# A change to a kernel

A Trainium2 kernel in raw Bass. Each change is traced through the code before it is run; then its result is given, and at the end why.

## The inputs

From the reference program:

~~~python
kernel_name = 'mk_gnn_ffn_d1_gnn_r8_6375b1'
~~~

The reference program's inputs, by name, type and shape:

~~~text
x: float32 [1250, 512]
src: int32 [21250]
dst: int32 [21250]
edge_weight: float32 [21250]
L0_gnn_alpha: float32 [1]
L0_gnn_beta: float32 [1]
L0_gnn_sigma: float32 [1]
L0_ffn_W_ih: float32 [4, 2048, 512]
L0_ffn_W_hh: float32 [4, 2048, 512]
L0_ffn_b_ih: float32 [4, 2048]
L0_ffn_b_hh: float32 [4, 2048]
L0_ffn_W_sel: float32 [4, 1536]
L0_ffn_b_sel: float32 [4]
~~~

## The kernel

This version passes the check below.

~~~python
import concourse.bass as bass
from concourse import mybir
from contextlib import ExitStack
def gnn_then_selected_lstm(
    nc: bass.Bass,
    x: bass.AP,
    src_main: bass.AP,
    src_tail: bass.AP,
    dst_main: bass.AP,
    dst_tail: bass.AP,
    ew_main: bass.AP,
    ew_tail: bass.AP,
    scalars: bass.AP,
    w_ih: bass.AP,
    w_hh: bass.AP,
    b_ih: bass.AP,
    b_hh: bass.AP,
    w_sel_state: bass.AP,
    w_sel_x: bass.AP,
    out: bass.AP,
):
    f32, f16, i32, u32 = mybir.dt.float32, mybir.dt.float16, mybir.dt.int32, mybir.dt.uint32
    ALU, ACT, AX = mybir.AluOpType, mybir.ActivationFunctionType, mybir.AxisListType
    P = 128
    N, D = x.shape
    RT = -(-N // P)
    NP = RT * P
    LAST = N - (RT - 1) * P
    KC = D // P
    S = w_sel_x.shape[2]
    G = 4
    SUB = D // P
    EC = src_main.shape[1]
    ET = src_tail.shape[0]
    ECP = -(-(EC + 1) // 2) * 2
    NN = NP * NP
    CW = NN // P + 1
    ITERS = 10
    COLS = [(c, min(512, NP - c)) for c in range(0, NP, 512)]
    TB = 250
    TBN = N // TB
    TG = 25
    NBLK = N // TG
    EPS = 1e-5
    A, B = 11, 13
    GATE_SCALE = float(2 ** (A + B + 1))
    W_COLS = S * KC * 4 * D
    adj = [nc.dram_tensor(f"adjacency_{b}", (P * CW,), f32, kind="Internal").ap() for b in range(2)]
    gx_dram = nc.dram_tensor("gate_inputs", (S, P, N, G * SUB), f32, kind="Internal").ap()
    lx_dram = nc.dram_tensor("logit_inputs", (NP, S), f32, kind="Internal").ap()
    pick_dram = nc.dram_tensor("guessed_sets", (NP,), i32, kind="Internal").ap()
    x1_dram = nc.dram_tensor("x1_rows", (NP, D), f32, kind="Internal").ap()
    ctx = ExitStack()
    with ctx:
        def sb(name, shape, dt, where=ctx):
            return where.enter_context(nc.sbuf_tensor(name, shape, dt))
        def sem(name):
            return ctx.enter_context(nc.semaphore(name))
        ident = sb("ident", [P, P], f32)
        ones = sb("ones", [P, P], f32)
        xT = sb("xT", [P, KC, NP], f32)
        scal = sb("scal", [1, 3 + S], f32)
        scal_b = sb("scal_b", [P, 3 + S], f32)
        ab = sb("ab", [P, 4], f32)
        stats = sb("stats", [P, RT, 6], f32)
        mv = sb("mv", [P, RT, 2], f32)
        rstd = sb("rstd", [P, RT], f32)
        square = sb("square", [P, RT], f32)
        root = sb("root", [P, RT], f32)
        newton = sb("newton", [P, RT], f32)
        ramp = sb("ramp", [P, S], f32)
        biases = sb("biases", [P, S * G * SUB], f32)
        bias2 = sb("bias2", [P, S * G * SUB], f32)
        wselx = sb("wselx", [P, KC, S], f32)
        wsel = sb("wsel", [P, S, 2 * SUB], f32)
        lx_t = sb("lx_t", [P, RT, S], f32)
        lx_w = sb("lx_w", [P, RT, S], f32)
        lx_m = sb("lx_m", [P, RT], f32)
        pick_t = sb("pick_t", [P, RT], i32)
        with ExitStack() as graph:
            X = sb("X", [P, RT, D], f32, graph)
            O0 = sb("O0", [P, RT, D], f32, graph)
            O1 = sb("O1", [P, RT, D], f32, graph)
            Adj = sb("Adj", [P, RT, NP], f32, graph)
            Adj1 = sb("Adj1", [P, CW], f32, graph)
            sim = sb("sim", [P, 2, NP], f32, graph)
            not_ident = sb("not_ident", [P, P], f32, graph)
            below = sb("below", [P, P], f32, graph)
            src_i = sb("src_i", [P, ECP], i32, graph)
            dst_i = sb("dst_i", [P, ECP], i32, graph)
            src_f = sb("src_f", [P, ECP], f32, graph)
            dst_f = sb("dst_f", [P, ECP], f32, graph)
            ew = sb("ew", [P, ECP], f32, graph)
            key = sb("key", [P, ECP], f32, graph)
            to_dump = sb("to_dump", [P, ECP], f32, graph)
            dump_i = sb("dump_i", [P, 1], i32, graph)
            dump_f = sb("dump_f", [P, 1], f32, graph)
            kdiag = sb("kdiag", [P, 2, P], f32, graph)
            same = sb("same", [P, 2, P], f32, graph)
            junk = sb("junk", [P, 2, P], f32, graph)
            earlier = sb("earlier", [P, 2], f32, graph)
            shift = sb("shift", [P, 2], f32, graph)
            total = sb("total", [P, 2, 1], f32, graph)
            where_ = sb("where_", [P, 2, 1], u32, graph)
            sumsq = sb("sumsq", [P, RT], f32, graph)
            den = sb("den", [P, RT], f32, graph)
            adn = sb("adn", [P, RT], f32, graph)
            bdn = sb("bdn", [P, RT], f32, graph)
        XB = Adj1[:, 0:RT * D].rearrange("p (t d) -> p t d", t=RT)
        WH = sb("WH", [P, S * KC, 2, 4, D], f16)
        with ExitStack() as project:
            wst = sb("wst", [P, 2, 2, D], f32, project)
            wih = sb("wih", [P, G, KC, D], f32, project)
            gstage = sb("gstage", [P, TB, G * SUB], f32, project)
        gateT = sb("gateT", [P, G * SUB, 33], f32)
        gates = sb("gates", [P, G * SUB], f32)
        acts = sb("acts", [P, G * SUB + SUB], f32)
        cprod = sb("cprod", [P, 2 * SUB], f32)
        osig = sb("osig", [P, SUB], f32)
        tanc = sb("tanc", [P, SUB], f32)
        hfull = sb("hfull", [P, SUB], f32)
        hparts = sb("hparts", [P, SUB, 17], f16)
        lprod = sb("lprod", [P, S, 2 * SUB + 1], f32)
        lpart = sb("lpart", [P, S], f32)
        lmax = sb("lmax", [1, 1], f32)
        lmark = sb("lmark", [1, S], f32)
        pick = sb("pick", [1, 1], i32)
        hist = xT
        gblk = sb("gblk", [P, 2, S, TG, G * SUB], f32)
        lx_row = sb("lx_row", [1, NP, S], f32)
        pick_row = sb("pick_row", [1, NP], i32)
        x1_t = sb("x1_t", [P, 2, D], f32)
        out_t = sb("out_t", [P, 2, D], f32)
        ps = ctx.enter_context(nc.psum_tensor("ps", [P, 8, 512], f32))
        gate_ps = ps[:, 0, :]
        logit_ps = ps[0:1, 1, 0:S]
        seal_ps = ps[0:1, 2, 0:1]
        x_in = sem("x_in")
        square_ready = sem("square_ready")
        root_ready = sem("root_ready")
        edges_in = sem("edges_in")
        adj_zeroed = sem("adj_zeroed")
        places_free = [sem(f"places_free{b}") for b in range(2)]
        small_in = sem("small_in")
        zero_set = sem("zero_set")
        consts = sem("consts")
        masks = sem("masks")
        v = sem("v")
        a = sem("a")
        scal_mm = sem("scal_mm")
        ab_ready = sem("ab_ready")
        xn_ready = sem("xn_ready")
        trans_mm = sem("trans_mm")
        trans_out = sem("trans_out")
        edge_ready = sem("edge_ready")
        kd_ready = [sem(f"kd_ready{b}") for b in range(2)]
        kr_ready = [sem(f"kr_ready{b}") for b in range(2)]
        same_ready = [sem(f"same_ready{b}") for b in range(2)]
        earlier_ready = [sem(f"earlier_ready{b}") for b in range(2)]
        shift_ready = [sem(f"shift_ready{b}") for b in range(2)]
        total_mm = [sem(f"total_mm{b}") for b in range(2)]
        edge_out = [sem(f"edge_out{b}") for b in range(2)]
        places_ready = [sem(f"places_ready{b}") for b in range(2)]
        prop_ready = sem("prop_ready")
        scattered = [sem(f"scattered{b}") for b in range(2)]
        adj_in = sem("adj_in")
        adj_sum = sem("adj_sum")
        sim_mm = sem("sim_mm")
        sim_masked = sem("sim_masked")
        sim_exp = sem("sim_exp")
        adj_ready = sem("adj_ready")
        deg_mm = sem("deg_mm")
        prop_mm = sem("prop_mm")
        o_part = sem("o_part")
        o_ready = sem("o_ready")
        x1_ready = sem("x1_ready")
        x1_out = sem("x1_out")
        y_ready = sem("y_ready")
        lx_mm = sem("lx_mm")
        lx_ready = sem("lx_ready")
        lx_out = sem("lx_out")
        graph_free = sem("graph_free")
        wih_in = [sem(f"wih_in{g}") for g in range(G)]
        proj_mm = sem("proj_mm")
        proj_out = sem("proj_out")
        gx_stored = sem("gx_stored")
        whh_in = [sem(f"whh_in{b}") for b in range(2)]
        whh_scaled = [sem(f"whh_scaled{b}") for b in range(2)]
        whh_high = [sem(f"whh_high{b}") for b in range(2)]
        whh_low = [sem(f"whh_low{b}") for b in range(2)]
        rows_in = sem("rows_in")
        gblk_in = [sem(f"gblk_in{b}") for b in range(2)]
        gblk_used = [sem(f"gblk_used{b}") for b in range(2)]
        lx0_set = sem("lx0_set")
        lx_next = sem("lx_next")
        hist_free = sem("hist_free")
        h_ready = sem("h_ready")
        lpart_ready = sem("lpart_ready")
        logits_mm = sem("logits_mm")
        lmax_ready = sem("lmax_ready")
        lmark_ready = sem("lmark_ready")
        pick_ready = sem("pick_ready")
        scatter_seen = sem("scatter_seen")
        pick_seen = sem("pick_seen")
        gates_mm = sem("gates_mm")
        turned = sem("turned")
        gx_set = sem("gx_set")
        gates_ready = sem("gates_ready")
        acts_ready = sem("acts_ready")
        cprod_ready = sem("cprod_ready")
        osig_ready = sem("osig_ready")
        c_ready = sem("c_ready")
        tanc_ready = sem("tanc_ready")
        h_high = sem("h_high")
        h_full = sem("h_full")
        lprod_c = sem("lprod_c")
        lprod_h = sem("lprod_h")
        x1_back = [sem(f"x1_back{b}") for b in range(2)]
        out_mm = sem("out_mm")
        out_sum = sem("out_sum")
        out_done = [sem(f"out_done{b}") for b in range(2)]
        EIT = ECP // 2
        NCH = len(COLS)
        TQ = [(q, min(4, RT - q)) for q in range(0, RT, 4)]
        NTQ = KC * len(TQ)
        block = ctx.enter_context(nc.Block())
        @block.sync
        def _(sp):
            sp.wait_ge(zero_set, 1)
            sp.dma_start(X[:, 0:RT - 1, :], x[0:(RT - 1) * P, :].rearrange("(t p) d -> p t d", p=P)).then_inc(x_in, 16)
            sp.dma_start(X[0:LAST, RT - 1, :], x[(RT - 1) * P:N, :]).then_inc(x_in, 16)
            sp.wait_ge(zero_set, 2)
            for b in range(2):
                sp.dma_start(adj[b].rearrange("(p n) -> p n", p=P), Adj1[:, :]).then_inc(adj_zeroed, 16)
            for b in range(2):
                sp.wait_ge(scattered[b], 16 * EIT)
            sp.dma_start(Adj[:, :, :], adj[0][0:NN].rearrange("(t p n) -> p t n", p=P, n=NP)).then_inc(adj_in, 16)
            sp.dma_start(Adj1[:, 0:RT * NP].rearrange("p (t n) -> p t n", t=RT),
                         adj[1][0:NN].rearrange("(t p n) -> p t n", p=P, n=NP)).then_inc(adj_in, 16)
            sp.wait_ge(x1_ready, 1)
            sp.dma_start(x1_dram.rearrange("(t p) d -> p t d", p=P), X[:, :, :]).then_inc(x1_out, 16)
            sp.wait_ge(lx_ready, 1)
            sp.dma_start(lx_dram.rearrange("(t p) s -> p t s", p=P), lx_t[:, :, :]).then_inc(lx_out, 16)
            sp.dma_start(pick_dram.rearrange("(t p) -> p t", p=P), pick_t[:, :], allow_slow_non_contiguous=True).then_inc(lx_out, 16)
            sp.wait_ge(x1_out, 16)
            sp.wait_ge(graph_free, 1)
            for g in range(G):
                sp.dma_start(wih[:, g, :, :].rearrange("p k n -> p (k n)"), w_ih[:, 0, g, :]).then_inc(wih_in[g], 16)
            def store(s, tb):
                sp.wait_ge(proj_out, sp.snap((s * TBN + tb + 1) * (G * SUB) + 8))
                sp.dma_start(gx_dram[bass.ds(s, 1), :, bass.ds(tb * TB, TB), :].rearrange("a p t c -> p (a t c)"),
                             gstage[:, :, :].rearrange("p t c -> p (t c)")).then_inc(gx_stored, 16)
            with sp.Fori(0, S - 1) as s:
                with sp.Fori(0, TBN - 1) as tb:
                    store(s, tb)
                for g in range(G):
                    sp.wait_ge(proj_mm, sp.snap((s * TBN + TBN - 1) * (G * SUB) + (g + 1) * SUB))
                    sp.dma_start(wih[:, g, :, :].rearrange("p k n -> p (k n)"),
                                 w_ih[:, bass.ds(s + 1, 1), g, :].rearrange("p a n -> p (a n)")).then_inc(wih_in[g], 16)
                store(s, TBN - 1)
            with sp.Fori(0, TBN) as tb:
                store(S - 1, tb)
            sp.wait_ge(gx_stored, 16 * (S * TBN + 1))
            sp.wait_ge(lx_out, 32)
            for b in range(2):
                sp.wait_ge(whh_low[b], S * KC + 1)
            sp.dma_start(lx_row[0:1, :, :], lx_dram.rearrange("(a t) s -> a t s", a=1)).then_inc(rows_in, 16)
            sp.dma_start(pick_row[0:1, :], pick_dram.rearrange("(a t) -> a t", a=1)).then_inc(rows_in, 16)
            def load_block(t0, b):
                sp.dma_start(gblk[:, b, :, :, :].rearrange("p s t c -> p s (t c)"),
                             gx_dram[:, :, bass.ds(t0, TG), :].rearrange("s p t c -> p s (t c)")).then_inc(gblk_in[b], 16)
            for b in range(2):
                load_block(b * TG, b)
            with sp.Fori(1, NBLK // 2) as i:
                n = sp.snap(i)
                for b in range(2):
                    sp.wait_ge(gblk_used[b], n)
                    load_block(i * (2 * TG) + b * TG, b)
            for t in range(RT):
                b = t % 2
                if t >= 2:
                    sp.wait_ge(out_sum, SUB * (t - 1))
                sp.dma_start(x1_t[:, b, :], x1_dram[t * P:(t + 1) * P, :]).then_inc(x1_back[b], 16)
            for b in range(2):
                sp.wait_ge(out_done[b], 16 * (RT // 2))
        @block.gpsimd
        def _(pool):
            pool.wait_ge(consts, 1)
            pool.affine_select(out=below[:, :], in_=ones[:, :], compare_op=ALU.is_gt, fill=0.0, base=0,
                               pattern=[[-1, P]], channel_multiplier=1).then_inc(masks, 1)
            pool.affine_select(out=not_ident[:, :], in_=ones[:, :], compare_op=ALU.not_equal, fill=0.0, base=0,
                               pattern=[[-1, P]], channel_multiplier=1).then_inc(masks, 1)
            pool.wait_ge(consts, 2)
            pool.affine_select(out=ident[:, :], in_=ident[:, :], compare_op=ALU.not_equal, fill=1.0, base=0,
                               pattern=[[-1, P]], channel_multiplier=1).then_inc(masks, 1)
            pool.iota(dump_i[:, :], pattern=[[0, 1]], base=NN, channel_multiplier=1).then_inc(masks, 1)
            last_word = pool.alloc_register("last_word")
            pool.reg_mov(last_word, P * CW - 1)
            pool.wait_ge(adj_zeroed, 32)
            for b in range(2):
                pool.sem_inc(places_free[b], 1)
            with pool.Fori(0, EIT) as i:
                n = pool.snap(i + 1)
                n16 = pool.snap(i * 16 + 16)
                for b in range(2):
                    pool.wait_ge(places_ready[b], n)
                    pool.wait_ge(edge_out[b], n)
                    pool.sem_inc(scatter_seen, 1)
                    pool.indirect_dma_start(
                        out=adj[b].rearrange("(n a) -> n a", a=1),
                        out_offset=bass.IndirectOffsetOnAxis(ap=where_[:, b, :], axis=0),
                        in_=total[:, b, :], in_offset=None, compute_op=ALU.add,
                        bounds_check=last_word, oob_is_err=True).then_inc(scattered[b], 16)
                for b in range(2):
                    pool.wait_ge(scattered[b], n16)
                    pool.sem_inc(places_free[b], 1)
            for b in range(2):
                pool.sem_inc(whh_low[b], 1)
            with pool.Fori(0, S * KC) as i:
                n = pool.snap(i + 1)
                for b in range(2):
                    pool.wait_ge(whh_high[b], n)
                    pool.tensor_tensor(WH[:, bass.ds(i, 1), 1, 2 * b:2 * b + 2, :].rearrange("p a j n -> p (a j n)"),
                                       wst[:, b, :, :].rearrange("p j n -> p (j n)"),
                                       WH[:, bass.ds(i, 1), 0, 2 * b:2 * b + 2, :].rearrange("p a j n -> p (a j n)"),
                                       ALU.subtract).then_inc(whh_low[b], 1)
            pool.wait_ge(rows_in, 32)
            pool.wait_ge(lx_ready, 2)
            pool.tensor_copy(lprod[0:1, :, 2 * SUB], lx_row[0:1, 0, :]).then_inc(lx0_set, 1)
            with pool.Fori(0, N) as t:
                n = pool.snap(t + 1)
                pool.wait_ge(lpart_ready, n)
                pool.tensor_copy(lprod[0:1, :, 2 * SUB:2 * SUB + 1].rearrange("a s c -> a (s c)"),
                                 lx_row[0:1, bass.ds(t + 1, 1), :].rearrange("a t s -> a (t s)")).then_inc(lx_next, 1)
                pool.wait_ge(h_full, n)
                pool.tensor_copy(hist[:, :, bass.ds(t, 1)].rearrange("p s t -> p (s t)"), hfull[:, :]).then_inc(hist_free, 1)
        @block.scalar
        def _(act):
            chain = [0]
            def link(ins):
                chain[0] += 1
                ins.then_inc(a, 1)
                act.wait_ge(a, chain[0])
            act.dma_start(scal[:, :], scalars).then_inc(small_in, 16)
            act.dma_start(biases[:, :], b_ih).then_inc(small_in, 16)
            act.dma_start(bias2[:, :], b_hh).then_inc(small_in, 16)
            act.dma_start(wselx[:, :, :], w_sel_x).then_inc(small_in, 16)
            act.dma_start(wsel[:, :, :], w_sel_state).then_inc(small_in, 16)
            act.wait_ge(edge_ready, 1)
            for tile, main, tail in ((src_i, src_main, src_tail), (dst_i, dst_main, dst_tail), (ew, ew_main, ew_tail)):
                act.dma_start(tile[:, 0:EC], main).then_inc(edges_in, 16)
                act.dma_start(tile[0:ET, EC:EC + 1], tail).then_inc(edges_in, 16)
            act.wait_ge(scal_mm, 2)
            act.activation(ab[:, 0:2], scal_b[:, 0:2], ACT.Exp).then_inc(ab_ready, 1)
            act.activation(ab[:, 2:3], scal_b[:, 2:3], ACT.Exp, scale=-2.0).then_inc(ab_ready, 1)
            def take_root(n):
                act.wait_ge(square_ready, n)
                act.activation(root[:, :], square[:, :], ACT.Sqrt).then_inc(root_ready, 1)
            take_root(1)
            take_root(2)
            def evacuate_transposes(first):
                for k in range(KC):
                    for q, (r0, m) in enumerate(TQ):
                        i = first + k * len(TQ) + q
                        act.wait_ge(trans_mm, i + 1)
                        act.activation(xT[:, k, r0 * P:(r0 + m) * P], ps[:, i % 8, 0:m * P], ACT.Copy).then_inc(trans_out, 1)
            evacuate_transposes(0)
            act.wait_ge(ab_ready, 3)
            for r in range(RT):
                for c, (c0, m) in enumerate(COLS):
                    act.wait_ge(sim_mm, NCH * r + c + 1)
                    if c0 <= r * P < c0 + m:
                        act.wait_ge(sim_masked, r + 1)
                    if r >= 2:
                        act.wait_ge(adj_ready, r - 1)
                    act.activation(sim[:, r % 2, c0:c0 + m], ps[:, 2 + 3 * (r % 2) + c, 0:m], ACT.Exp,
                                   scale=ab[:, 3:4]).then_inc(sim_exp, 1)
            take_root(3)
            evacuate_transposes(NTQ)
            act.wait_ge(x1_out, 16)
            act.wait_ge(graph_free, 1)
            w_v = w_hh.rearrange("p (c b n) -> p c b n", c=S * KC, b=2)
            with act.Fori(0, S * KC) as i:
                n = act.snap(i + 1)
                n2 = act.snap(i * 2 + 2)
                n16 = act.snap(i * 16 + 16)
                for b in range(2):
                    act.wait_ge(whh_low[b], n)
                    act.dma_start(wst[:, b, :, :].rearrange("p j n -> p (j n)"),
                                  w_v[:, bass.ds(i, 1), b, :].rearrange("p a n -> p (a n)")).then_inc(whh_in[b], 16)
                for b in range(2):
                    act.wait_ge(whh_in[b], n16)
                    act.activation(wst[:, b, :, 0:3 * P], wst[:, b, :, 0:3 * P], ACT.Copy, scale=float(2 ** (A - 1))).then_inc(whh_scaled[b], 1)
                    act.activation(wst[:, b, :, 3 * P:D], wst[:, b, :, 3 * P:D], ACT.Copy, scale=float(2 ** A)).then_inc(whh_scaled[b], 1)
                for b in range(2):
                    act.wait_ge(whh_scaled[b], n2)
                    act.activation(WH[:, bass.ds(i, 1), 0, 2 * b:2 * b + 2, :].rearrange("p a j n -> p (a j n)"),
                                   wst[:, b, :, :].rearrange("p j n -> p (j n)"), ACT.Copy).then_inc(whh_high[b], 1)
            act.activation(root[:, :], square[:, :], ACT.Tanh)
            with act.Fori(0, NBLK // 2) as i:
                nb = act.snap(i * 16 + 16)
                for b in range(2):
                    act.wait_ge(gblk_in[b], nb)
                    with act.Fori(0, TG) as tl:
                        n = act.snap(i * (2 * TG) + tl + (b * TG + 1))
                        act.wait_ge(pick_ready, n)
                        act.sem_inc(pick_seen, 1)
                        r = act.value_load(pick[0:1, 0:1], min_val=1, max_val=S)
                        act.activation(gateT[:, :, 32:33].rearrange("p c a -> p (c a)"),
                                       gblk[:, b, bass.ds(r - 1, 1), bass.ds(tl, 1), :].rearrange("p s t c -> p (s t c)"),
                                       ACT.Copy).then_inc(gx_set, 1)
                        act.wait_ge(gates_ready, n)
                        act.activation(acts[:, 0:G * SUB], gates[:, :], ACT.Tanh, scale=1.0 / GATE_SCALE).then_inc(acts_ready, 1)
                        act.wait_ge(c_ready, n)
                        act.activation(tanc[:, :], acts[:, G * SUB:G * SUB + SUB], ACT.Tanh, scale=0.5).then_inc(tanc_ready, 1)
                    act.sem_inc(gblk_used[b], 1)
            for t in range(RT):
                b = t % 2
                rows = P if t < RT - 1 else LAST
                act.wait_ge(out_sum, SUB * (t + 1))
                act.dma_start(out[t * P:t * P + rows, :], out_t[0:rows, b, :]).then_inc(out_done[b], 16)
        @block.vector
        def _(dve):
            chain = [0]
            def link(ins):
                chain[0] += 1
                ins.then_inc(v, 1)
                dve.wait_ge(v, chain[0])
            dve.memset(X[:, RT - 1, :], 0.0).then_inc(zero_set, 1)
            dve.memset(Adj1[:, :], 0.0).then_inc(zero_set, 1)
            dve.memset(ones[:, :], 1.0).then_inc(consts, 1)
            dve.memset(ident[:, :], 0.0).then_inc(consts, 1)
            dve.memset(src_i[:, :], 0)
            dve.memset(dst_i[:, :], 0)
            dve.memset(ew[:, :], 0.0).then_inc(edge_ready, 1)
            for s in range(S):
                link(dve.memset(ramp[:, s:s + 1], float(S - s)))
            dve.wait_ge(scal_mm, 1)
            dve.tensor_copy(scal_b[:, :], ps[:, 7, 0:3 + S]).then_inc(scal_mm, 1)
            dve.wait_ge(ab_ready, 2)
            dve.tensor_scalar(ab[:, 3:4], ab[:, 2:3], 0.25, None, ALU.mult).then_inc(ab_ready, 1)
            roots = [0]
            def inverse_root(to):
                roots[0] += 1
                dve.sem_inc(square_ready, 1)
                dve.wait_ge(root_ready, roots[0])
                link(dve.reciprocal(to[:, :], root[:, :]))
                link(dve.tensor_tensor(newton[:, :], to[:, :], to[:, :], ALU.mult))
                link(dve.tensor_tensor(newton[:, :], newton[:, :], square[:, :], ALU.mult))
                link(dve.tensor_scalar(newton[:, :], newton[:, :], -0.5, 1.5, ALU.mult, ALU.add))
                link(dve.tensor_tensor(to[:, :], to[:, :], newton[:, :], ALU.mult))
            def layernorm_stats():
                for r in range(RT):
                    dve.bn_stats(stats[:, r, :], X[:, r, :]).then_inc(v, 1)
                    chain[0] += 1
                dve.wait_ge(v, chain[0])
                for r in range(RT):
                    dve.bn_aggr(mv[:, r, :], stats[:, r, :]).then_inc(v, 1)
                    chain[0] += 1
                dve.wait_ge(v, chain[0])
                link(dve.tensor_scalar(square[:, :], mv[:, :, 1], EPS, None, ALU.add))
                inverse_root(rstd)
            dve.wait_ge(x_in, 32)
            layernorm_stats()
            for r in range(RT):
                link(dve.tensor_scalar(O0[:, r, :], X[:, r, :], mv[:, r, 0:1], rstd[:, r:r + 1], ALU.subtract, ALU.mult))
                link(dve.scalar_tensor_tensor(out=O1[:, r, :], in0=O0[:, r, :], scalar=1.0, in1=O0[:, r, :],
                                              op0=ALU.mult, op1=ALU.mult, accum_out=sumsq[:, r:r + 1]))
            link(dve.tensor_scalar(square[:, :], sumsq[:, :], 1e-12, None, ALU.max))
            inverse_root(sumsq)
            for r in range(RT):
                dve.tensor_scalar(O1[:, r, :], O0[:, r, :], sumsq[:, r:r + 1], None, ALU.mult).then_inc(xn_ready, 1)
            dve.wait_ge(masks, 4)
            link(dve.tensor_copy(dump_f[:, :], dump_i[:, :]))
            dve.wait_ge(edges_in, 16 * 6)
            link(dve.tensor_copy(src_f[:, :], src_i[:, :]))
            link(dve.tensor_copy(dst_f[:, :], dst_i[:, :]))
            for c in range(EC, ECP):
                link(dve.tensor_copy(key[:, c:c + 1], dump_f[:, :]))
            link(dve.scalar_tensor_tensor(out=key[:, 0:EC], in0=dst_f[:, 0:EC], scalar=float(NP), in1=src_f[:, 0:EC],
                                          op0=ALU.mult, op1=ALU.add))
            link(dve.scalar_tensor_tensor(out=key[0:ET, EC:EC + 1], in0=dst_f[0:ET, EC:EC + 1], scalar=float(NP),
                                          in1=src_f[0:ET, EC:EC + 1], op0=ALU.mult, op1=ALU.add))
            link(dve.tensor_scalar(to_dump[:, :], key[:, :], dump_f[:, 0:1], -1.0, ALU.subtract, ALU.mult))
            with dve.Fori(0, EIT) as i:
                n = dve.snap(i + 1)
                kcol = [key[:, bass.ds(i * 2 + b, 1)] for b in range(2)]
                dcol = [to_dump[:, bass.ds(i * 2 + b, 1)] for b in range(2)]
                for b in range(2):
                    dve.tensor_scalar(kdiag[:, b, :], ident[:, :], kcol[b], None, ALU.mult).then_inc(kd_ready[b], 1)
                for b in range(2):
                    dve.wait_ge(kr_ready[b], n)
                    dve.tensor_scalar(same[:, b, :], ps[:, 2 * b, 0:P], kcol[b], None, ALU.is_equal).then_inc(same_ready[b], 1)
                    dve.scalar_tensor_tensor(out=junk[:, b, :], in0=ps[:, 2 * b, 0:P], scalar=kcol[b], in1=below[:, :],
                                             op0=ALU.is_equal, op1=ALU.mult, accum_out=earlier[:, b:b + 1]).then_inc(earlier_ready[b], 1)
                for b in range(2):
                    dve.wait_ge(earlier_ready[b], n)
                    dve.scalar_tensor_tensor(out=shift[:, b:b + 1], in0=earlier[:, b:b + 1], scalar=1.0, in1=dcol[b],
                                             op0=ALU.min, op1=ALU.mult).then_inc(shift_ready[b], 1)
                for b in range(2):
                    dve.wait_ge(shift_ready[b], n)
                    dve.wait_ge(places_free[b], n)
                    dve.tensor_tensor(where_[:, b, :], shift[:, b:b + 1], kcol[b], ALU.add).then_inc(places_ready[b], 1)
                    dve.wait_ge(total_mm[b], n)
                    dve.tensor_copy(total[:, b, :], ps[:, 2 * b + 1, 0:1]).then_inc(edge_out[b], 1)
            dve.wait_ge(adj_in, 32)
            for r in range(RT):
                dve.tensor_tensor(Adj[:, r, :], Adj[:, r, :], Adj1[:, r * NP:(r + 1) * NP], ALU.add).then_inc(adj_sum, 1)
            for r in range(RT):
                c = r // 4
                q = r * P - COLS[c][0]
                dve.wait_ge(sim_mm, NCH * r + c + 1)
                blk = ps[:, 2 + 3 * (r % 2) + c, q:q + P]
                dve.tensor_tensor(blk, blk, not_ident[:, :], ALU.mult).then_inc(sim_masked, 1)
                dve.wait_ge(adj_sum, r + 1)
                dve.wait_ge(sim_exp, NCH * (r + 1))
                dve.tensor_tensor(Adj[:, r, :], Adj[:, r, :], sim[:, r % 2, :], ALU.mult).then_inc(adj_ready, 1)
            dve.wait_ge(deg_mm, 1)
            link(dve.tensor_scalar(den[:, :], ps[:, 0, 0:RT], ab[:, 0:1], ab[:, 1:2], ALU.mult, ALU.add))
            link(dve.tensor_scalar(den[:, :], den[:, :], ab[:, 0:1], None, ALU.add))
            link(dve.reciprocal(den[:, :], den[:, :]))
            link(dve.tensor_scalar(adn[:, :], den[:, :], ab[:, 0:1], None, ALU.mult))
            link(dve.tensor_scalar(bdn[:, :], den[:, :], ab[:, 1:2], None, ALU.mult))
            for r in range(RT):
                link(dve.tensor_scalar(XB[:, r, :], O0[:, r, :], bdn[:, r:r + 1], None, ALU.mult))
            dve.sem_inc(prop_ready, 1)
            with dve.Fori(0, ITERS // 2) as i:
                for half, (old, new) in enumerate(((O0, O1), (O1, O0))):
                    for r in range(RT):
                        dve.scalar_tensor_tensor(out=new[:, r, :], in0=old[:, r, :], scalar=adn[:, r:r + 1], in1=XB[:, r, :],
                                                 op0=ALU.mult, op1=ALU.add).then_inc(o_part, 1)
                    for r in range(RT):
                        n = dve.snap(i * (2 * RT) + (half * RT + r + 1))
                        dve.wait_ge(o_part, n)
                        dve.wait_ge(prop_mm, n)
                        dve.scalar_tensor_tensor(out=new[:, r, :], in0=ps[:, r % 8, :], scalar=adn[:, r:r + 1], in1=new[:, r, :],
                                                 op0=ALU.mult, op1=ALU.add).then_inc(o_ready, 1)
                    dve.wait_ge(o_ready, n)
            dve.wait_ge(o_ready, ITERS * RT)
            for r in range(RT):
                link(dve.tensor_tensor(X[:, r, :], X[:, r, :], O0[:, r, :], ALU.add))
            dve.sem_inc(x1_ready, 1)
            layernorm_stats()
            for r in range(RT):
                dve.tensor_scalar(O1[:, r, :], X[:, r, :], mv[:, r, 0:1], rstd[:, r:r + 1], ALU.subtract, ALU.mult).then_inc(y_ready, 1)
            dve.wait_ge(small_in, 16 * 5)
            dve.wait_ge(lx_mm, 1)
            bsel = scal_b[:, 3:3 + S].rearrange("p (a s) -> p a s", a=1).broadcast_to([P, RT, S])
            link(dve.tensor_tensor(lx_t[:, :, :], ps[:, 0, 0:RT * S].rearrange("p (t s) -> p t s", s=S), bsel, ALU.add))
            link(dve.memset(lx_t[0:1, 0, :], 0.0))
            link(dve.memset(lx_t[0:1, 0, 0:1], 1.0))
            link(dve.tensor_reduce(lx_m[:, :], lx_t[:, :, :], AX.X, ALU.max))
            link(dve.tensor_tensor(lx_w[:, :, :], lx_t[:, :, :], lx_m[:, :].rearrange("p (t a) -> p t a", a=1).broadcast_to([P, RT, S]), ALU.is_ge))
            link(dve.tensor_tensor(lx_w[:, :, :], lx_w[:, :, :], ramp[:, :].rearrange("p (a s) -> p a s", a=1).broadcast_to([P, RT, S]), ALU.mult))
            dve.tensor_reduce(pick_t[:, :], lx_w[:, :, :], AX.X, ALU.max).then_inc(lx_ready, 1)
            link(dve.tensor_tensor(biases[:, :], biases[:, :], bias2[:, :], ALU.add))
            bv = biases[:, :].rearrange("p (s g c) -> p s g c", s=S, g=G)
            link(dve.tensor_scalar(bv[:, :, 0:3, :], bv[:, :, 0:3, :], GATE_SCALE / 2, None, ALU.mult))
            link(dve.tensor_scalar(bv[:, :, 3:4, :], bv[:, :, 3:4, :], GATE_SCALE, None, ALU.mult))
            link(dve.tensor_scalar(wsel[:, :, 0:SUB], wsel[:, :, 0:SUB], 0.5, None, ALU.mult))
            link(dve.tensor_scalar(wsel[:, :, SUB:2 * SUB], wsel[:, :, SUB:2 * SUB], float(2.0 ** -(B + 1)), None, ALU.mult))
            dve.wait_ge(graph_free, 1)
            dve.wait_ge(x1_out, 16)
            dve.sem_inc(proj_out, 8)
            dve.sem_inc(gx_stored, 16)
            with dve.Fori(0, S) as s:
                with dve.Fori(0, TBN) as tb:
                    stored = dve.snap((s * TBN + tb) * 16 + 16)
                    for c in range(G * SUB):
                        if c == 0:
                            dve.wait_ge(gx_stored, stored)
                        dve.wait_ge(proj_mm, dve.snap((s * TBN + tb) * (G * SUB) + (c + 1)))
                        dve.tensor_scalar(gstage[:, :, c], ps[:, c % 8, 0:TB], GATE_SCALE if c // SUB == 3 else GATE_SCALE / 2,
                                          biases[:, bass.ds(s * (G * SUB) + c, 1)], ALU.mult, ALU.add).then_inc(proj_out, 1)
            for b in range(2):
                dve.wait_ge(whh_low[b], S * KC + 1)
            dve.wait_ge(gx_stored, 16 * (S * TBN + 1))
            dve.wait_ge(proj_mm, S * TBN * G * SUB)
            dve.wait_ge(proj_out, S * TBN * G * SUB + 8)
            link(dve.memset(gateT[:, :, :], 0.0))
            link(dve.memset(gate_ps, 0.0))
            link(dve.memset(acts[:, G * SUB:G * SUB + SUB], 0.0))
            link(dve.memset(lprod[:, :, :], 0.0))
            dve.sem_inc(lx_ready, 1)
            dve.memset(hparts[:, :, :], 0.0).then_inc(h_ready, 1)
            dve.sem_inc(hist_free, 1)
            dve.wait_ge(lx0_set, 1)
            dve.tensor_reduce(lpart[:, :], lprod[:, :, :], AX.X, ALU.add).then_inc(lpart_ready, 1)
            def choose(n):
                dve.wait_ge(logits_mm, n)
                dve.tensor_reduce(lmax[:, :], logit_ps, AX.X, ALU.max).then_inc(lmax_ready, 1)
                dve.wait_ge(lmax_ready, n)
                dve.scalar_tensor_tensor(out=lmark[:, :], in0=logit_ps, scalar=lmax[:, 0:1], in1=ramp[0:1, :],
                                         op0=ALU.is_ge, op1=ALU.mult).then_inc(lmark_ready, 1)
                dve.wait_ge(lmark_ready, n)
                dve.tensor_reduce(pick[:, :], lmark[:, :], AX.X, ALU.max).then_inc(pick_ready, 1)
            def cell(n):
                dve.wait_ge(gates_mm, n)
                dve.transpose(gateT[:, :, 0:32], gate_ps.rearrange("p (c q) -> p c q", q=32)).then_inc(turned, 1)
                dve.wait_ge(turned, n)
                dve.wait_ge(gx_set, n)
                dve.tensor_reduce(gates[:, :], gateT[:, :, 0:33:16], AX.X, ALU.add).then_inc(gates_ready, 1)
                dve.wait_ge(acts_ready, n)
                dve.scalar_tensor_tensor(out=cprod[:, :], in0=acts[:, 0:2 * SUB], scalar=1.0, in1=acts[:, 3 * SUB:5 * SUB],
                                         op0=ALU.add, op1=ALU.mult).then_inc(cprod_ready, 1)
                dve.tensor_scalar(osig[:, :], acts[:, 2 * SUB:3 * SUB], 1.0, float(2 ** B), ALU.add, ALU.mult).then_inc(osig_ready, 1)
                dve.wait_ge(cprod_ready, n)
                dve.scalar_tensor_tensor(out=acts[:, 4 * SUB:5 * SUB], in0=cprod[:, SUB:2 * SUB], scalar=0.5, in1=cprod[:, 0:SUB],
                                         op0=ALU.mult, op1=ALU.add).then_inc(c_ready, 1)
                dve.wait_ge(c_ready, n)
                dve.tensor_tensor(lprod[:, :, 0:SUB], acts[:, 4 * SUB:5 * SUB].rearrange("p (a c) -> p a c", a=1).broadcast_to([P, S, SUB]),
                                  wsel[:, :, 0:SUB], ALU.mult).then_inc(lprod_c, 1)
                dve.wait_ge(osig_ready, n)
                dve.wait_ge(tanc_ready, n)
                dve.tensor_tensor(hparts[:, :, 0], osig[:, :], tanc[:, :], ALU.mult).then_inc(h_high, 1)
                dve.wait_ge(hist_free, n)
                dve.tensor_tensor(hfull[:, :], osig[:, :], tanc[:, :], ALU.mult).then_inc(h_full, 1)
                dve.wait_ge(h_high, n)
                dve.wait_ge(h_full, n)
                dve.tensor_tensor(hparts[:, :, 16], hfull[:, :], hparts[:, :, 0], ALU.subtract).then_inc(h_ready, 1)
            def logit_parts(n):
                dve.tensor_tensor(lprod[:, :, SUB:2 * SUB], hfull[:, :].rearrange("p (a c) -> p a c", a=1).broadcast_to([P, S, SUB]),
                                  wsel[:, :, SUB:2 * SUB], ALU.mult).then_inc(lprod_h, 1)
                dve.wait_ge(lprod_c, n)
                dve.wait_ge(lprod_h, n)
                dve.wait_ge(lx_next, n)
                dve.tensor_reduce(lpart[:, :], lprod[:, :, :], AX.X, ALU.add).then_inc(lpart_ready, 1)
            choose(1)
            with dve.Fori(0, N - 1) as t:
                n = dve.snap(t + 1)
                after = dve.snap(t + 2)
                cell(n)
                logit_parts(n)
                choose(after)
            cell(N)
            for t in range(RT):
                b = t % 2
                rows = P if t < RT - 1 else LAST
                if t >= 2:
                    dve.wait_ge(out_done[b], 16 * (t // 2))
                dve.wait_ge(x1_back[b], 16 * (t // 2 + 1))
                dve.wait_ge(out_mm, t + 1)
                x1_v = x1_t[0:rows, b, :].rearrange("p (j s q) -> p s j q", j=4, s=SUB)
                out_v = out_t[0:rows, b, :].rearrange("p (j s q) -> p s j q", j=4, s=SUB)
                for s in range(SUB):
                    dve.scalar_tensor_tensor(out=out_v[:, s, :, :],
                                             in0=ps[0:rows, 2 + b, s * P:(s + 1) * P].rearrange("p (j q) -> p j q", j=4),
                                             scalar=float(2.0 ** -(B + 1)), in1=x1_v[:, s, :, :],
                                             op0=ALU.mult, op1=ALU.add).then_inc(out_sum, 1)
        @block.tensor
        def _(pe):
            pe.wait_ge(consts, 1)
            pe.wait_ge(small_in, 16 * 5)
            nc.tensor.matmul(ps[:, 7, 0:3 + S], ones[0:1, :], scal[0:1, :], start=True, stop=True).then_inc(scal_mm, 1)
            pe.wait_ge(masks, 4)
            pe.wait_ge(scal_mm, 2)
            def transposes(src, first, ready, want):
                for k in range(KC):
                    for q, (r0, m) in enumerate(TQ):
                        i = first + k * len(TQ) + q
                        if i >= 8:
                            pe.wait_ge(trans_out, i - 7)
                        for r in range(r0, r0 + m):
                            if k == 0:
                                pe.wait_ge(ready, r + 1)
                            last = nc.tensor.transpose(ps[:, i % 8, (r - r0) * P:(r - r0 + 1) * P],
                                                       src[:, r, k * P:(k + 1) * P], ident[:, :])
                        last.then_inc(trans_mm, 1)
            transposes(O1, 0, xn_ready, 0)
            pe.wait_ge(trans_out, NTQ)
            with pe.Fori(0, EIT) as i:
                n = pe.snap(i + 1)
                for b in range(2):
                    pe.wait_ge(kd_ready[b], n)
                    nc.tensor.matmul(ps[:, 2 * b, 0:P], ones[:, :], kdiag[:, b, :], start=True, stop=True).then_inc(kr_ready[b], 1)
                for b in range(2):
                    pe.wait_ge(same_ready[b], n)
                    nc.tensor.matmul(ps[:, 2 * b + 1, 0:1], same[:, b, :], ew[:, bass.ds(i * 2 + b, 1)],
                                     start=True, stop=True).then_inc(total_mm[b], 1)
            pe.wait_ge(edge_out[0], EIT)
            pe.wait_ge(edge_out[1], EIT)
            for r in range(RT):
                for c, (c0, m) in enumerate(COLS):
                    if r >= 2:
                        pe.wait_ge(sim_exp, NCH * (r - 2) + c + 1)
                    for k in range(KC):
                        last = nc.tensor.matmul(ps[:, 2 + 3 * (r % 2) + c, 0:m], xT[:, k, r * P:(r + 1) * P],
                                                xT[:, k, c0:c0 + m], start=(k == 0), stop=(k == KC - 1))
                    last.then_inc(sim_mm, 1)
            pe.wait_ge(adj_ready, RT)
            for r in range(RT):
                for c in range(RT):
                    last = nc.tensor.matmul(ps[:, 0, r:r + 1], Adj[:, c, r * P:(r + 1) * P], ones[:, 0:1],
                                            start=(c == 0), stop=(c == RT - 1))
            last.then_inc(deg_mm, 1)
            pe.wait_ge(prop_ready, 1)
            with pe.Fori(0, ITERS // 2) as i:
                for half, old in enumerate((O0, O1)):
                    if half == 1:
                        pe.wait_ge(o_ready, pe.snap(i * (2 * RT) + RT))
                    for r in range(RT):
                        if r >= 8:
                            pe.wait_ge(o_ready, pe.snap(i * (2 * RT) + (half * RT + r - 7)))
                        for c in range(RT):
                            last = nc.tensor.matmul(ps[:, r % 8, :], Adj[:, c, r * P:(r + 1) * P], old[:, c, :],
                                                    start=(c == 0), stop=(c == RT - 1))
                        last.then_inc(prop_mm, 1)
                pe.wait_ge(o_ready, pe.snap(i * (2 * RT) + 2 * RT))
            transposes(O1, NTQ, y_ready, 0)
            pe.wait_ge(trans_out, 2 * NTQ)
            pe.sem_inc(graph_free, 1)
            for t in range(RT):
                for k in range(KC):
                    last = nc.tensor.matmul(ps[:, 0, t * S:(t + 1) * S], xT[:, k, t * P:(t + 1) * P], wselx[:, k, :],
                                            start=(k == 0), stop=(k == KC - 1))
            last.then_inc(lx_mm, 1)
            pe.wait_ge(lx_ready, 1)
            with pe.Fori(0, S) as s:
                n16 = pe.snap(s * 16 + 16)
                with pe.Fori(0, TBN) as tb:
                    for g in range(G):
                        pe.wait_ge(wih_in[g], n16)
                        for u in range(SUB):
                            c = g * SUB + u
                            done = pe.snap((s * TBN + tb) * (G * SUB) + (c + 1))
                            pe.wait_ge(proj_out, done)
                            for k in range(KC):
                                last = nc.tensor.matmul(ps[:, c % 8, 0:TB], wih[:, g, k, u * P:(u + 1) * P],
                                                        xT[:, k, bass.ds(tb * TB, TB)], start=(k == 0), stop=(k == KC - 1))
                            last.then_inc(proj_mm, 1)
            for b in range(2):
                pe.wait_ge(whh_low[b], S * KC + 1)
            def products(s, n):
                pe.wait_ge(h_ready, n)
                for k in range(KC):
                    for part in range(2):
                        if k == 1 and part == 0:
                            pe.wait_ge(lpart_ready, n)
                            nc.tensor.matmul(logit_ps, ones[:, 0:1], lpart[:, :], start=True, stop=True).then_inc(logits_mm, 1)
                        for j in range(4):
                            nc.tensor.matmul(gate_ps[32 * j:32 * j + 17, :], hparts[:, k, :], WH[:, s * KC + k, part, j, :],
                                                    start=(k == 0 and part == 0), stop=(k == KC - 1 and part == 1),
                                                    tile_position=(0, 32 * j))
            passes = pe.alloc_register("passes")
            step = pe.alloc_register("step")
            guess = pe.alloc_register("guess")
            chosen = pe.alloc_register("chosen")
            pe.reg_mov(passes, N)
            pe.reg_mov(step, 1)
            pe.wait_ge(rows_in, 32)
            pe.sem_inc(pick_seen, 1)
            pe.reg_load(guess, pick_row[0:1, 0:1])
            with pe.Fori(0, passes):
                n = pe.snap(step, min_val=1, max_val=N)
                with pe.If_lt(guess, 3):
                    with pe.If_lt(guess, 2):
                        products(3, n)
                    with pe.Else():
                        products(2, n)
                with pe.Else():
                    with pe.If_lt(guess, 4):
                        products(1, n)
                    with pe.Else():
                        products(0, n)
                pe.wait_ge(pick_ready, n)
                pe.sem_inc(pick_seen, 1)
                pe.reg_load(chosen, pick[0:1, 0:1])
                with pe.If_eq(chosen, guess):
                    nc.tensor.matmul(seal_ps, hparts[:, 0, 0:1], hparts[:, 0, 0:1], start=True, stop=True).then_inc(gates_mm, 1)
                    pe.reg_load(guess, pick_row[0:1, bass.ds(n, 1)])
                    pe.reg_add(step, step, 1)
                with pe.Else():
                    pe.sem_inc(logits_mm, -1)
                    pe.reg_mov(guess, chosen)
                    pe.reg_add(passes, passes, 1)
            pe.wait_ge(hist_free, N + 1)
            for t in range(RT):
                rows = P if t < RT - 1 else LAST
                if t >= 2:
                    pe.wait_ge(out_sum, SUB * (t - 1))
                for s in range(SUB):
                    last = nc.tensor.transpose(ps[0:rows, 2 + t % 2, s * P:(s + 1) * P], hist[:, s, t * P:t * P + rows], ident[:, :])
                last.then_inc(out_mm, 1)
def kernel(**inputs):
    import numpy as np
    import concourse.bacc as bacc
    from concourse import mybir as mb
    from concourse.bass_utils import run_bass_kernel_spmd
    get = {k: np.asarray(val) for k, val in inputs.items()}
    P, D, S = 128, get["x"].shape[1], get["L0_ffn_W_ih"].shape[0]
    edges = get["src"].shape[0]
    main = edges // P * P
    order = [0, 1, 3, 2]
    def cut(a):
        return a[:main].reshape(P, main // P), a[main:].reshape(edges - main, 1)
    def by_unit(a):
        a = a.reshape(S, 4, 4, 4, 32)[::-1, order]
        return a.transpose(2, 4, 0, 1, 3).reshape(P, S * 16)
    whh = get["L0_ffn_W_hh"].reshape(S, 4, 4, P, 4, 4, 32)[:, order]
    whh = whh.transpose(4, 6, 0, 5, 2, 1, 3).reshape(P, S * 4 * 4 * D)
    wih = get["L0_ffn_W_ih"].reshape(S, 4, 4, 4, 32, 4, P)[::-1, order]
    wih = wih.transpose(6, 0, 1, 5, 3, 2, 4).reshape(P, S, 4, 4 * D)
    wsel = get["L0_ffn_W_sel"]
    wsel_h = wsel[:, 0:D].reshape(S, 4, 4, 32).transpose(1, 3, 0, 2).reshape(P, S, 4)
    wsel_c = wsel[:, D:2 * D].reshape(S, 4, 4, 32).transpose(1, 3, 0, 2).reshape(P, S, 4)
    src_main, src_tail = cut(get["src"])
    dst_main, dst_tail = cut(get["dst"])
    ew_main, ew_tail = cut(get["edge_weight"])
    arrays = {
        "x": get["x"],
        "src_main": src_main, "src_tail": src_tail,
        "dst_main": dst_main, "dst_tail": dst_tail,
        "ew_main": ew_main, "ew_tail": ew_tail,
        "scalars": np.concatenate([get["L0_gnn_alpha"], get["L0_gnn_beta"], get["L0_gnn_sigma"], get["L0_ffn_b_sel"]]).reshape(1, 3 + S),
        "w_ih": wih, "w_hh": whh,
        "b_ih": by_unit(get["L0_ffn_b_ih"]), "b_hh": by_unit(get["L0_ffn_b_hh"]),
        "w_sel_state": np.concatenate([wsel_c, wsel_h], axis=2),
        "w_sel_x": wsel[:, 2 * D:3 * D].reshape(S, 4, P).transpose(2, 1, 0),
    }
    nc = bacc.Bacc("TRN2", target_bir_lowering=False, num_devices=1)
    given, args = {}, []
    for name, a in arrays.items():
        a = np.ascontiguousarray(a)
        given[f"in_{name}"] = a
        args.append(nc.dram_tensor(f"in_{name}", a.shape, mb.dt.from_np(a.dtype), kind="ExternalInput").ap())
    out = nc.dram_tensor("out_rows", get["x"].shape, mb.dt.from_np(get["x"].dtype), kind="ExternalOutput").ap()
    gnn_then_selected_lstm(nc, *args, out)
    r = run_bass_kernel_spmd(nc, [given], core_ids=[0])
    return r.results[0]["out_rows"]
~~~

## The check

Each version is built for the chip and then run in the instruction-level simulator with its race detector on. The run must end, and the outputs must be finite and agree with the reference within bounds. A version can fail by a data race, a semaphore race, a deadlock, NaN or inf, wrong values, a read of memory that it has not written, or a refusal by the build. The simulator fills memory that was never written with NaN and refuses most reads of bytes that still belong to an earlier tile. The race detector takes semaphore waits and drains, with what follows from them, as order. Queue order serves between TensorE's matmuls and transposes, except in the row-tile case below; on another engine it does not order a compute instruction's write after an earlier compute instruction's read, whatever the distance. It also counts as data races, when nothing orders them, two engines on one PSUM bank and 32-partition quadrant, reads included; two matmuls from different row tiles of one tiling mode into one bank and quadrant; and two Pool instructions in which different Q7 cores both read or both write the same 16 partitions, the cores being counted from each operand's start partition. A wait on an engine's compute instruction covers its earlier compute instructions. Most reads of SBUF or PSUM bytes last written under another tensor's name are refused, padding included.

## Change 1, to the kernel above

~~~diff
--- before.py
+++ after.py
@@ -42,6 +42,7 @@
     TG = 25
     NBLK = N // TG
     EPS = 1e-5
+    WARM = 3
     A, B = 11, 13
     GATE_SCALE = float(2 ** (A + B + 1))
     W_COLS = S * KC * 4 * D
@@ -767,6 +768,8 @@
                 pe.reg_load(chosen, pick[0:1, 0:1])
                 with pe.If_eq(chosen, guess):
                     nc.tensor.matmul(seal_ps, hparts[:, 0, 0:1], hparts[:, 0, 0:1], start=True, stop=True).then_inc(gates_mm, 1)
+                    for _ in range(WARM):
+                        nc.tensor.matmul(ps[:, 2, :], WH[:, 0, 0, 0, 0:P], WH[:, 0, 0, 0, :], start=True, stop=True)
                     pe.reg_load(guess, pick_row[0:1, bass.ds(n, 1)])
                     pe.reg_add(step, step, 1)
                 with pe.Else():
~~~

### Trace

1. The diff.
   - Hunk 1 adds the Python constant `WARM = 3`; no buffer is touched.
   - Hunk 2 adds three matmuls in the `If_eq(chosen, guess)` branch, after the seal. Each writes `ps[:, 2, :]` (bank 2, 128 partitions, 512 columns) and reads `WH[:, 0, 0, 0, 0:P]` and `WH[:, 0, 0, 0, :]`. No semaphore is added.

2. Are the operands legal? `WH` is `[P, S * KC, 2, 4, D]` in f16. The host reshapes fix D = 4·128 = 512. The stationary operand is therefore [128, 128] and the moving one [128, 512], both f16 in SBUF from partition 0 with unit step. The output is 128 x 512 fp32 = 2048 bytes per partition. The Trainium skill's PSUM page limits one matmul output to one 2 KiB bank, so it fits exactly. K = 128 and M = 128 use the whole array.

3. Who writes `WH[:, 0, 0, 0, :]` before the first read? ScalarE at i = 0, b = 0 writes `WH[:, bass.ds(i, 1), 0, 0:2, :]` with `whh_high[0]` +1. This covers j = 0 and all 512 columns. Pool waits `whh_high[b], n` before its subtraction, which increments `whh_low[b]`. PE waits `whh_low[b], S * KC + 1`: one seed plus S·KC subtractions, so every write is covered. No later line writes `WH`. The stationary slice is part of the same written range, so no unwritten byte is read. The values are fp16 of weights times 2^10, since j = 0 covers both the scaled column parts (2^11 in columns from 384 of each row), and products summed over 128 rows stay finite in fp32.

4. Who last used bank 2 before the first step? Earlier only `seal_ps` touched it here, on one partition; now all four quadrants and all columns are written. In the projection, DVE reads `ps[:, c % 8, 0:TB]`; the last bank-2 read is c = 10, increment number total - 5. PE's own last `proj_out` wait asks for total, which with the seed of 8 proves only total - 8 reads. Is that read open? DVE itself waits `proj_out, S * TBN * G * SUB + 8` before the `hparts` memset that increments `h_ready` to 1, and `products` begins with `pe.wait_ge(h_ready, n)` with n = 1. That puts every projection read before the first warm matmul. ScalarE's bank-2 uses, in the similarity and transposes, precede `trans_out, 2 * NTQ`, on which PE waited.

5. Does anybody touch bank 2 during the recurrence? DVE reads `gate_ps` (bank 0) in `transpose`, and `logit_ps` (bank 1) in `choose`. ScalarE reads SBUF only, and Pool reads SBUF only. At step 1 the seal raises `gates_mm` to 1, DVE turns bank 0 while the warm matmuls fill bank 2: distinct banks, no collision. A middle step, say n = 500, is the same, for the banks do not rotate.

6. Could the extra writes clear accumulation state that matters? `start=True` clears bits in bank 2 only. The gate group lies in bank 0 and closed with its last `part == 1` matmul; the logit group is in bank 1. Nothing reads bank 2 until the output phase.

7. Are the PE neighbours ordered? Seal and warm matmuls overlap at `ps[0:1, 2, 0:1]`, both on TensorE with 128 contraction rows, hence no distinct row tiles. The gate matmuls use `tile_position=(0, 32 * j)`, row 0 too, in another bank. TensorE matmuls complete in program order, as its page states. The `reg_load(guess, ...)` and `reg_add` touch neither `ps` nor `WH`.

8. What of `hparts`? DVE's overwrite follows `gates_mm` n through gates, acts and tanc. The seal is the last reader of `hparts`, and its increment is still on it; the warm matmuls read only `WH`, so their trailing after the increment exposes nothing.

9. Do counts change? On a wrong guess the `Else` branch issues no warm matmul; `logits_mm` goes back by one and `passes` grows as before. On a right guess `gates_mm` rises exactly once. No wait gains or loses an increment, so no deadlock or semaphore race arises.

10. The last trip, n = N: three warm matmuls are issued, then `pe.wait_ge(hist_free, N + 1)`. Transposes for t = 0 write `ps[0:rows, 2, ...]` on the same engine, after them in order. DVE reads bank 2 after `out_mm, t + 1`, whose increment rides on the last transpose, so it covers the warm writes. Each transpose overwrites its 128 columns and four of them cover all 512, so no warm value leaks.

11. Weighing: no fault found. The riskiest access is the first full-width write of bank 2 against DVE's projection reads; it is closed by DVE's `wait_ge(proj_out, S * TBN * G * SUB + 8)` followed by `h_ready`. The forecast is that the version passes, with only added PE time.

Verdict before the run: it passes the check (chance of passing: 96 in 100).

### Result

The version passed the check.

## Why change 1 passed

A near version failed with a data race:

~~~text
RaceCondition: Single-core race (core 0)
WRITE(hparts) without proper synchronization with prior op READ(hparts) which is PE instruction #2995, but this WRITE is only synchronized with PE instructions through #2991.
Prior Instruction I-2533 :  PE Matmult out=[dt.float32@ps_set+1024:[[4096, 17], [1, 512]]] in=[dt.float16@WH_set:[[65536, 128], [1, 512]], dt.float16@hparts_set:[[68, 128], [1, 17]]] start_tensor_calc=True stop_tensor_calc=True tile_size=(128, 32) tile_position=(0, 0) 
[cut]
~~~

From that version to this one:

~~~diff
--- before.py
+++ after.py
@@ -43,5 +43,5 @@
     NBLK = N // TG
     EPS = 1e-5
-    WARM = 4
+    WARM = 3
     A, B = 11, 13
     GATE_SCALE = float(2 ** (A + B + 1))
@@ -770,5 +770,5 @@
                     nc.tensor.matmul(seal_ps, hparts[:, 0, 0:1], hparts[:, 0, 0:1], start=True, stop=True).then_inc(gates_mm, 1)
                     for _ in range(WARM):
-                        nc.tensor.matmul(ps[0:17, 2, :], hparts[:, 0, :], WH[:, 0, 0, 0, :], start=True, stop=True)
+                        nc.tensor.matmul(ps[:, 2, :], WH[:, 0, 0, 0, 0:P], WH[:, 0, 0, 0, :], start=True, stop=True)
                     pe.reg_load(guess, pick_row[0:1, bass.ds(n, 1)])
                     pe.reg_add(step, step, 1)
~~~

The change could most easily have broken at `hparts`. DVE overwrites `hparts[:, :, 0]` after `tanc_ready`, a chain that begins at `dve.wait_ge(gates_mm, n)`. That increment rides on the seal matmul, so the wait covers the seal and earlier TensorE work, and nothing issued later.

The warm matmuls come after the seal and carry no increment. Here both operands are `WH[:, 0, 0, 0, ...]`, which nobody writes after `whh_low` reaches `S * KC + 1`, so no later write needs ordering against them.

The near version read `hparts[:, 0, :]` instead. Its message names that Matmult, with `in=` on `hparts_set` and 17 columns, output at offset 1024 (bank 2). It says the write to `hparts` is synchronized only through #2991 while the read is #2995. The gap of four equals `WARM = 4`, so #2991 is likely the seal and #2995 the last warm matmul. Going from four to three alone would leave such reads uncovered (not run).

The checker's stated rule decides this: a wait on an engine's compute instruction covers its earlier compute instructions. The message's "only synchronized with PE instructions through" agrees.

Bank 2 stays private to TensorE in the loop. DVE's projection reads are closed by its wait for `S * TBN * G * SUB + 8` before the memset that raises `h_ready`. The output reads follow `out_mm`.

On a chip. No chip run of this version is shown, and a pass in the simulator leaves that open.

The trace in hindsight. The forecast was right. Step 8 decided it: "the warm matmuls read only `WH`, so their trailing after the increment exposes nothing", which is exactly what the near version lacked. Step 3 supplies the other half, that no later line writes `WH`. The ranking in step 11 put bank 2 first as the riskiest access, though the near version's run points to `hparts`; the closing of bank 2 is itself sound. Recounted: c = 10 is the read numbered total - 5, and the last `proj_out` wait of TensorE proves total - 8. The pass settles, for the checker, the bank 2 doubts of steps 4, 5 and 10. No step rested on left-out lines.

To carry over. When unsignalled matmuls are added after the one that carries the increment, check that no other engine later overwrites their operands on the strength of that increment, and that no other engine touches their output bank unordered.
